# A change to a kernel

A Trainium2 kernel in raw Bass. Each change is traced through the code before it is run; then its result is given, and at the end why.

## The inputs

From the reference program:

~~~python
kernel_name = 'mk_flamingo_gated_d1_seqx_r4_0f1a32'
~~~

The reference program's inputs, by name, type and shape:

~~~text
x: float32 [2, 1024, 256]
ctx_1024: float32 [2, 77, 256]
g_xattn: float32 [1]
g_ffn: float32 [1]
L0_xattn_Wq: float32 [256, 256]
L0_xattn_bq: float32 [256]
L0_xattn_Wk: float32 [256, 256]
L0_xattn_bk: float32 [256]
L0_xattn_Wv: float32 [256, 256]
L0_xattn_bv: float32 [256]
L0_xattn_Wo: float32 [256, 256]
L0_xattn_bo: float32 [256]
L0_ffn_w_gate: float32 [704, 256]
L0_ffn_w_up: float32 [704, 256]
L0_ffn_w_down: float32 [256, 704]
~~~

## The kernel

This version passes the check below. Parts that the changes do not touch are left out, as marked.

~~~python
from contextlib import ExitStack
import numpy as np
import concourse.bass as bass
from concourse import mybir
F32 = mybir.dt.float32
F32R = mybir.dt.float32r
BF16 = mybir.dt.bfloat16
U16 = mybir.dt.uint16
ALU = mybir.AluOpType
ACT = mybir.ActivationFunctionType
AX = mybir.AxisListType
P = 128
B, L, D = 2, 1024, 256
S = 77
NH, HD = 16, 16
I = 704
BLK = 16
KC = D // P
TILES = B * L // P
HPC = P // HD
GH = 4
NG = NH // GH
GW = GH * S
SC = (NH * S + P - 1) // P
SLOTS = 3
VW = HD + 1
JW = 256
JS = [min(JW, I - j * JW) for j in range((I + JW - 1) // JW)]
NJ = len(JS)
HC = (I + P - 1) // P
XB, HB = D // BLK, I // BLK
EPS = 1e-5
C0 = 1.5 * 2.0 ** 22
BELOW_1 = 1.0 - 2.0 ** -24
FIRST_LOOP, TRIPS = 5, 4
def head_base(c):
    return min(c * P // S, NH - SLOTS)
def constants():
    ident = np.eye(P, dtype=np.float32)
    row = np.arange(P)
    kmask = (row[:, None] // HD == np.arange(HPC)[None, :]).astype(np.float32)
# ... lines 42 to 47 left out
def build(nc, x, ctx, g_x, g_f, Wq, bq, Wk, bk, Wv, bv, Wo, bo, Wg, Wu, Wd, ident_c, kmask_c, vmask_c, out):
    with ExitStack() as st:
        def sb(name, shape, dt=F32):
            return st.enter_context(nc.sbuf_tensor(name, shape, dt))
        def sem(name):
            return st.enter_context(nc.semaphore(name))
        X = sb("X", [P, TILES * D])
        ident = sb("ident", [P, P])
        kmask = sb("kmask", [P, HPC])
        vblk = sb("vblk", [P, B, SC, SLOTS * VW])
        wq = sb("wq", [P, KC, D])
        wk = sb("wk", [P, KC, D])
# ... lines 60 to 67 stand in the diff
        gbo = sb("gbo", [P, D])
        gates = sb("gates", [P, 2])
        tg = sb("tg", [P, 2])
        mhalf = sb("mhalf", [P, 1])
        eps = sb("eps", [P, 1])
        below1 = sb("below1", [P, 1])
# ... lines 74 to 80 stand in the diff
        kh = sb("kh", [P, B, KC, HPC * S], F32R)
        kl = sb("kl", [P, B, KC, HPC * S], F32R)
        wgh = sb("wgh", [P, KC, 2 * I], F32R)
        wgl = sb("wgl", [P, KC, 2 * I], F32R)
        wdT = sb("wdT", [P, HC, D])
        PIECES = [("gu", 0, 4), ("gu", 4, 4), ("gu", 8, 3), ("dn", 0, 1), ("dn", 1, 1)]
# ... lines 87 to 97 stand in the diff
        rstd1 = sb("rstd1", [P, 2])
        xn = sb("xn", [P, 2, D])
        xnT = sb("xnT", [P, 2, KC * P])
        qh = sb("qh", [P, 2, KC, P], F32R)
        ql = sb("ql", [P, 2, KC, P], F32R)
        negmax = sb("negmax", [P, 2, NH])
        probs = sb("probs", [P, 2, SC * P])
# ... lines 105 to 128 left out
        ha = sb("ha", [P, 2, I])
        hc = sb("hc", [P, 2, I], BF16)
        hq = sb("hq", [P, 2, HC * P])
        hT = sb("hT", [P, 2, HC * P])
        psS = [st.enter_context(nc.psum_tensor(f"psS{b}", [P, 512], F32)) for b in range(2)]
# ... lines 134 to 144 stand in the diff
        (q_st, q_mv, q_ve, q_rstd, q_xn, q_xg, q_xnT, q_xnTs, q_q, q_hi, q_lo) = [
            sem(n) for n in ("q_st", "q_mv", "q_ve", "q_rstd", "q_xn", "q_xg", "q_xnT", "q_xnTs", "q_q", "q_hi", "q_lo")]
        s_sc, s_mx, s_ex = sem("s_sc"), sem("s_mx"), sem("s_ex")
        (b_pT, b_pTs, b_pv, b_rc, b_at, b_atT, b_atTs, b_wo, b_x1, b_st, b_mv, b_ve, b_rstd, b_xn, b_max,
         b_scale, b_inv, b_a, b_c, b_cb, b_t, b_r, b_q) = [
            sem(n) for n in ("b_pT", "b_pTs", "b_pv", "b_rc", "b_at", "b_atT", "b_atTs", "b_wo", "b_x1",
# ... lines 151 to 158 left out
        def done(eng, s, per, n, k=None):
            if not isinstance(n, int) or n >= 0:
# ... lines 161 to 164 left out
        def free(eng, *readers):
# ... lines 166 to 171 stand in the diff
            return ap.rearrange("p (b k) -> p b k", k=BLK)
        def per_block(ap, nb):
            return ap.unsqueeze(2).to_broadcast([P, nb, BLK])
        def run(eng, iteration):
            for i in range(-1, FIRST_LOOP):
# ... lines 177 to 182 left out
        def wpiece(k):
            kind, a, m = PIECES[k]
            at = a * D if kind == "gu" else 2 * I * D // P + a * I
            w = m * (D if kind == "gu" else I)
            return at, w, w // BLK
        W_BANKS = [(k, lo, min(lo + 4 * P, 2 * I)) for lo in range(0, 2 * I, 4 * P) for k in range(KC)]
        def w_parts(lo, hi):
            cuts = []
            for up in range(2):
                for j in range(NJ):
                    r = up * I + j * JW
                    cuts.append((r, r + JS[j], 2 * JW * j + up * JS[j]))
            return [(max(a, lo), min(e, hi), to + max(a, lo) - a) for a, e, to in cuts if max(a, lo) < min(e, hi)]
        block = st.enter_context(nc.Block())
# ... lines 197 to 214 stand in the diff
                if live(n):
                    done(sp, d_out, 1, n)
                    if isinstance(n, int):
                        dst = ov[:, n // 2, b, :]
                    else:
                        dst = ov[:, bass.ds(n // 2, 1), b, :].rearrange("p t d -> p (t d)")
                    sp.dma_start(dst, Xt(n)).then_inc(d_st, 16)
            run(sp, iteration)
# ... lines 223 to 277 stand in the diff
                    done(act, b_pT, 3, n - 2)
                for k in range(GH):
                    hd = g * GH + k
                    ins = act.activation(probs[:, p, hd * S:(hd + 1) * S], psS[g % 2][:, k * S:(k + 1) * S],
                                         ACT.Exp, bias=negmax[:, p, hd:hd + 1])
                ins.then_inc(s_ex, 1)
            def tanh(n, p, j):
                done(act, c_gu, NJ, n, j + 1)
                act.activation(th[:, (p + j) % 2, 0:JS[j]], psG[(p + j) % 2][:, 0:JS[j]], ACT.Tanh,
                               scale=0.5).then_inc(c_th, 1)
            def iteration(i, par):
# ... lines 289 to 294 left out
                if live(i - 1):
                    n = i - 1
                    done(act, b_pT, 3, n, 2)
                    act.activation(pT[:, pb, 4 * P:8 * P], psT[0][:, :], ACT.Copy).then_inc(b_pTs, 1)
                    done(act, b_pT, 3, n, 3)
                    act.activation(pT[:, pb, 8 * P:], psT[1][:, 0:2 * P], ACT.Copy).then_inc(b_pTs, 1)
                if live(i):
                    exps(i, ps, 0)
                if live(i + 1):
                    n = i + 1
                    done(act, q_q, 1, n)
# ... lines 306 to 312 stand in the diff
                    done(act, c_gu, NJ, n - 2)
                    act.activation(xqh[:, pc].rearrange("p k t -> p (k t)"), psT[0][:, 0:KC * P],
                                   ACT.Copy).then_inc(c_hi, 1)
                if live(i - 3):
                    n = i - 3
                    done(act, d_a, 1, n)
                    done(act, d_r, 1, n - 2)
# ... lines 320 to 325 stand in the diff
                    n = i - 1
                    done(act, b_atT, 1, n)
                    done(act, b_wo, 1, n - 2)
# ... lines 329 to 334 stand in the diff
                    done(act, b_pT, 3, i, 1)
# ... lines 336 to 341 stand in the diff
                    n = i - 3
                    done(act, d_hT, 2, n, 1)
                    done(act, d_dn, 1, n - 2)
# ... lines 345 to 421 stand in the diff
                done_apart(dve, q_st, 1, n)
                dve.bn_aggr(mv1[:, p], st1[:, p]).then_inc(q_mv, 1)
            def norm_q_apply(n, p):
                done(dve, q_rstd, 1, n)
                done(dve, q_xnT, 1, n - 2)
                dve.tensor_scalar(xn[:, p], Xt(n), mv1[:, p, 0:1], rstd1[:, p:p + 1], ALU.subtract,
                                  ALU.mult).then_inc(q_xn, 1)
# ... lines 429 to 516 left out
            def iteration(i, par):
                pq, ps, pb, pc, pd = [(par + k) % 2 for k in (1, 0, 1, 0, 1)]
                if live(i - 2):
                    x_a(i - 2)
                if live(i - 4):
                    n = i - 4
                    done(dve, d_dn, 1, n)
                    dve.scalar_tensor_tensor(out=Xt(n), in0=psO[1][:, 0:D], scalar=tg[:, 1:2], in1=Xt(n),
# ... lines 525 to 536 stand in the diff
                    norm_q_stats(i + 2, ps)
# ... lines 538 to 543 left out
                if live(i + 1):
                    n = i + 1
# ... lines 546 to 552 stand in the diff
                    done(dve, c_hi, 1, n)
# ... lines 554 to 559 stand in the diff
                    norm_q_apply(i + 2, ps)
                if live(i - 3):
                    h_floor(i - 3, pd)
                if live(i - 1):
                    n = i - 1
                    o = psO[1][:, 0:NH * VW].rearrange("p (h v) -> p h v", v=VW)
# ... lines 566 to 569 left out
                if live(i - 1):
                    done(dve, b_rc, 1, n)
                    done(dve, b_atT, 1, n - 2)
                    dve.tensor_tensor(att[:, pb].rearrange("p (h v) -> p h v", v=HD), o[:, :, 0:HD],
                                      rsum[:, pb].unsqueeze(2).to_broadcast([P, NH, HD]), ALU.mult).then_inc(b_at, 1)
                if live(i - 2):
# ... lines 576 to 581 stand in the diff
                if live(i - 1):
# ... lines 583 to 604 left out
                if live(i - 2):
# ... lines 606 to 648 stand in the diff
                    pool.tensor_tensor(ha[:, pd], hc[:, pd], ha[:, pd], ALU.subtract).then_inc(d_r, 1)
                    done(pool, d_r, 1, n)
                    done(pool, d_hT, 2, n - 2)
                    pool.tensor_tensor(blocks(hq[:, pd, 0:I], HB), blocks(ha[:, pd], HB), per_block(hs[:, pd], HB),
                                       ALU.mult).then_inc(d_q, 1)
                if live(i - 1):
                    rstd(b_mv, b_ve, b_rstd, b_xn, mv2, ve2, rstd2, i - 1, pb)
                if live(i - 2):
                    n = i - 2
                    done(pool, d_inv, 1, n)
                    pool.tensor_tensor(hr[:, pc], hr[:, pc], below1[:, :].to_broadcast([P, HB]), ALU.mult).then_inc(d_hr, 1)
                    done(pool, d_hr, 1, n)
# ... lines 661 to 677 stand in the diff
            def mm3(o, ah, al, bh, bl, first, last):
# ... lines 679 to 735 stand in the diff
                    done(pe, s_ex, NG, n - 1, g + 3)
                k, at = g // 2, (g % 2) * GW
                mm3(psS[g % 2][:, 0:GW], qh[:, p, k], ql[:, p, k], kh[:, p, k, at:at + GW], kl[:, p, k, at:at + GW],
# ... lines 739 to 761 left out
            def iteration(i, par):
# ... lines 763 to 775 left out
                if live(i - 1):
                    free(pe, (q_xnTs, 1, i + 1, 1), (d_hTs, 2, i - 4, 2))
                    turn(psT[1], probs[:, pb, 8 * P:], 2).then_inc(b_pT, 1)
                if live(i + 1):
# ... lines 780 to 782 left out
                    for m in range(KC):
                        for k in range(KC):
# ... lines 785 to 790 stand in the diff
                    values(i - 1, pb, 0, SC // 2)
                if live(i - 2):
                    n = i - 2
                    done(pe, b_q, 1, n)
                    free(pe, (b_pTs, 3, i - 1, 2), (d_hTs, 2, i - 4, 1))
# ... lines 796 to 805 stand in the diff
                    free(pe, (b_pTs, 3, n, 3))
                    turn(psT[1], att[:, pb], KC).then_inc(b_atT, 1)
                if live(i - 2):
# ... lines 809 to 820 stand in the diff
                    free(pe, (c_lo, 1, i - 2, 1), (b_pTs, 3, i - 1, 2))
                    turn(psT[0], probs[:, ps], 4).then_inc(b_pT, 1)
                if live(i - 2):
                    gate_up(i - 2, pc, 2)
                if live(i - 3):
# ... lines 826 to 828 left out
                    turn(psT[0], hq[:, pd], 4).then_inc(d_hT, 1)
                    free(pe, (b_atTs, 1, i - 1, 1), (d_hTs, 2, i - 4, 2))
                    turn(psT[1], hq[:, pd, 4 * P:], 2).then_inc(d_hT, 1)
                    done(pe, d_hTs, 2, n)
                    free(pe, (b_at, 1, i - 1, 1), (d_out, 1, i - 4, 1))
                    for c in range(HC):
                        m = min(P, I - c * P)
# ... lines 836 to 847 stand in the diff
# ... lines 848 to 860 left out
~~~

## The check

Each version is built for the chip and then run in the instruction-level simulator with its race detector on. The run must end, and the outputs must be finite and agree with the reference within bounds. A version can fail by a data race, a semaphore race, a deadlock, NaN or inf, wrong values, a read of memory that it has not written, or a refusal by the build. The simulator fills memory that was never written with NaN and refuses most reads of bytes that still belong to an earlier tile.

## Change 1, to the kernel above

~~~diff
--- before.py
+++ after.py
@@ -60,8 +60,8 @@
         wv = sb("wv", [P, KC, D])
         wo = sb("wo", [P, KC, D])
         bqc = sb("bqc", [P, KC])
-        bqs = sb("bqs", [P, KC])
         bkc = sb("bkc", [P, KC])
+        bks = sb("bks", [P, KC])
         bvr = sb("bvr", [1, D])
         ones = sb("ones", [1, P])
         bo_b = sb("bo_b", [P, D])
@@ -74,7 +74,8 @@
         scratch = sb("scratch", [P, 1])
         ctxs = sb("ctxs", [S, B, D])
         ctxT = sb("ctxT", [P, KC, B, S])
-        ctxR = sb("ctxR", [P, B, KC, SC * P])
+        rows = sb("rows", [S, SLOTS * S])
+        vs = sb("vs", [S, B, D])
         kT = sb("kT", [P, KC, B * S])
         kTh = sb("kTh", [P, KC, B * S], F32R)
         kTl = sb("kTl", [P, KC, B * S])
@@ -87,11 +88,11 @@
         GU_PIECES = 3
         WMAX = 4 * D
         wraw = sb("wraw", [P, 2 * I * D // P + KC * I])
-        wa = sb("wa", [P, WMAX])
-        wc = sb("wc", [P, WMAX], BF16)
-        wm = sb("wm", [P, WMAX // BLK])
-        ws = sb("ws", [P, WMAX // BLK])
-        wr = sb("wr", [P, WMAX // BLK])
+        wa = sb("wa", [P, 2, WMAX])
+        wc = sb("wc", [P, 2, WMAX], BF16)
+        wm = sb("wm", [P, 2, WMAX // BLK])
+        ws = sb("ws", [P, 2, WMAX // BLK])
+        wr = sb("wr", [P, 2, WMAX // BLK])
         st1 = sb("st1", [P, 2, 6])
         mv1 = sb("mv1", [P, 2, 2])
         ve1 = sb("ve1", [P, 2])
@@ -134,11 +135,14 @@
         psG = [st.enter_context(nc.psum_tensor(f"psG{b}", [P, 512], F32)) for b in range(2)]
         psT = [st.enter_context(nc.psum_tensor(f"psT{b}", [P, 512], F32)) for b in range(2)]
         psO = [st.enter_context(nc.psum_tensor(f"psO{b}", [P, 512], F32)) for b in range(2)]
-        l_x = [sem(f"l_x{k}") for k in range(4)]
-        l_ctx, l_attw, l_small, l_wg, l_wd = sem("l_ctx"), sem("l_attw"), sem("l_small"), sem("l_wg"), sem("l_wd")
-        (s_fill, s_cT, s_cTs, s_rep, s_kT, s_kTs, s_ksp, s_kb, s_kbp, s_v, s_vb, s_tg, s_gbo, s_wqs) = [
-            sem(n) for n in ("s_fill", "s_cT", "s_cTs", "s_rep", "s_kT", "s_kTs", "s_ksp", "s_kb", "s_kbp", "s_v",
-                             "s_vb", "s_tg", "s_gbo", "s_wqs")]
+        X_PAIRS = [0, 1, 2, 4, TILES // 2]
+        l_x = [sem(f"l_x{k}") for k in range(len(X_PAIRS) - 1)]
+        (l_ctx, l_ident, l_wk, l_wq, l_wv, l_wo, l_vmask, l_bk, l_gates, l_bq, l_kmask, l_bv, l_bo, l_gate, l_up,
+         l_down) = [sem(n) for n in ("l_ctx", "l_ident", "l_wk", "l_wq", "l_wv", "l_wo", "l_vmask", "l_bk", "l_gates",
+                                     "l_bq", "l_kmask", "l_bv", "l_bo", "l_gate", "l_up", "l_down")]
+        (s_fill, s_const, s_rows, s_cT, s_cTs, s_kT, s_kTs, s_ksp, s_kh, s_kl, s_v, s_vs, s_vr, s_vb, s_tg, s_gbo,
+         s_bks) = [sem(n) for n in ("s_fill", "s_const", "s_rows", "s_cT", "s_cTs", "s_kT", "s_kTs", "s_ksp", "s_kh",
+                                    "s_kl", "s_v", "s_vs", "s_vr", "s_vb", "s_tg", "s_gbo", "s_bks")]
         (w_max, w_scale, w_inv, w_a, w_c, w_cb, w_t, w_r, w_q, w_T, w_hi, w_lo, w_dT, w_ds) = [
             sem(n) for n in ("w_max", "w_scale", "w_inv", "w_a", "w_c", "w_cb", "w_t", "w_r", "w_q", "w_T", "w_hi",
                              "w_lo", "w_dT", "w_ds")]
@@ -166,6 +170,8 @@
             for s, per, n, k in readers:
                 if live(n):
                     return done(eng, s, per, n, k)
+        def early(i, k):
+            return isinstance(i, int) and i == k
         def Xt(n):
             return X[:, n * D:(n + 1) * D] if isinstance(n, int) else X[:, bass.ds(n * D, D)]
         def blocks(ap, nb):
@@ -197,18 +203,23 @@
         @block.sync
         def _(sp):
             sp.dma_start(ctxs[:, :, :], ctx.rearrange("b s d -> s b d")).then_inc(l_ctx, 16)
-            sp.dma_start(ident[:, :], ident_c).then_inc(l_ctx, 16)
+            sp.dma_start(ident[:, :], ident_c).then_inc(l_ident, 16)
             xv = x.rearrange("b (t p) d -> p t b d", p=P)
             Xv = X[:, :].rearrange("p (t b d) -> p t b d", b=B, d=D)
-            sp.dma_start(wk[:, :, :], Wk.rearrange("(k p) n -> p k n", p=P)).then_inc(l_attw, 16)
+            def load_x(k):
+                a, e = X_PAIRS[k:k + 2]
+                for b in range(B):
+                    sp.dma_start(Xv[:, a:e, b], xv[:, a:e, b]).then_inc(l_x[k], 16)
+            sp.dma_start(wk[:, :, :], Wk.rearrange("(k p) n -> p k n", p=P)).then_inc(l_wk, 16)
+            load_x(0)
+            sp.dma_start(wq[:, :, :], Wq.rearrange("(k p) n -> p k n", p=P)).then_inc(l_wq, 16)
+            sp.dma_start(wv[:, :, :], Wv.rearrange("(k p) n -> p k n", p=P)).then_inc(l_wv, 16)
+            load_x(1)
             for b in range(B):
-                sp.dma_start(Xv[:, 0:2, b], xv[:, 0:2, b]).then_inc(l_x[0], 16)
-            sp.dma_start(wq[:, :, :], Wq.rearrange("(k p) n -> p k n", p=P)).then_inc(l_attw, 16)
-            sp.dma_start(wv[:, :, :], Wv.rearrange("(k p) n -> p k n", p=P)).then_inc(l_attw, 16)
-            for k in range(1, 4):
-                for b in range(B):
-                    sp.dma_start(Xv[:, 2 * k:2 * k + 2, b], xv[:, 2 * k:2 * k + 2, b]).then_inc(l_x[k], 16)
-            sp.dma_start(wo[:, :, :], Wo.rearrange("(k p) n -> p k n", p=P)).then_inc(l_attw, 16)
+                sp.dma_start(vblk[:, b].rearrange("p c v -> p (c v)"), vmask_c).then_inc(l_vmask, 16)
+            sp.dma_start(wo[:, :, :], Wo.rearrange("(k p) n -> p k n", p=P)).then_inc(l_wo, 16)
+            for k in range(2, len(l_x)):
+                load_x(k)
             ov = out.rearrange("b (t p) d -> p t b d", p=P)
             def iteration(i, par):
                 n, b = i - 4, par
@@ -223,55 +234,55 @@
             sp.wait_ge(d_st, 16 * TILES)
         @block.scalar
         def _(act):
-            act.dma_start(kmask[:, :], kmask_c).then_inc(l_small, 16)
-            act.dma_start(bkc[:, :], bk.rearrange("(k p) -> p k", p=P), allow_slow_non_contiguous=True).then_inc(l_small, 16)
-            act.dma_start(bqc[:, :], bq.rearrange("(k p) -> p k", p=P), allow_slow_non_contiguous=True).then_inc(l_small, 16)
-            act.dma_start(bvr[:, :], bv.rearrange("(a d) -> a d", a=1)).then_inc(l_small, 16)
-            act.dma_start(bo_b[:, :], bo.rearrange("(a d) -> a d", a=1).to_broadcast([P, D])).then_inc(l_small, 16)
-            act.dma_start(gates[:, 0:1], g_x.rearrange("(a d) -> a d", a=1).to_broadcast([P, 1])).then_inc(l_small, 16)
-            act.dma_start(gates[:, 1:2], g_f.rearrange("(a d) -> a d", a=1).to_broadcast([P, 1])).then_inc(l_small, 16)
-            for b in range(B):
-                act.dma_start(vblk[:, b].rearrange("p c v -> p (c v)"), vmask_c).then_inc(l_small, 16)
+            act.dma_start(bkc[:, :], bk.rearrange("(k p) -> p k", p=P), allow_slow_non_contiguous=True).then_inc(l_bk, 16)
+            act.dma_start(kmask[:, :], kmask_c).then_inc(l_kmask, 16)
+            act.dma_start(bqc[:, :], bq.rearrange("(k p) -> p k", p=P), allow_slow_non_contiguous=True).then_inc(l_bq, 16)
+            act.dma_start(gates[:, 0:1], g_x.rearrange("(a d) -> a d", a=1).to_broadcast([P, 1])).then_inc(l_gates, 16)
+            act.dma_start(gates[:, 1:2], g_f.rearrange("(a d) -> a d", a=1).to_broadcast([P, 1])).then_inc(l_gates, 16)
             NC = I // P
             R = I - NC * P
             gv = wraw[:, 0:2 * I * D // P].rearrange("p (c d) -> p c d", d=D)
-            act.dma_start(gv[:, 0:NC], Wg[0:NC * P, :].rearrange("(c p) d -> p c d", p=P)).then_inc(l_wg, 16)
-            act.dma_start(gv[0:R, NC], Wg[NC * P:I, :]).then_inc(l_wg, 16)
-            act.dma_start(gv[R:P, NC], Wu[0:P - R, :]).then_inc(l_wg, 16)
-            act.dma_start(gv[:, NC + 1:], Wu[P - R:I, :].rearrange("(c p) d -> p c d", p=P)).then_inc(l_wg, 16)
+            act.dma_start(gv[:, 0:NC], Wg[0:NC * P, :].rearrange("(c p) d -> p c d", p=P)).then_inc(l_gate, 16)
+            act.dma_start(bo_b[:, :], bo.rearrange("(a d) -> a d", a=1).to_broadcast([P, D])).then_inc(l_bo, 16)
+            act.dma_start(bvr[:, :], bv.rearrange("(a d) -> a d", a=1)).then_inc(l_bv, 16)
+            act.dma_start(gv[0:R, NC], Wg[NC * P:I, :]).then_inc(l_up, 16)
+            act.dma_start(gv[R:P, NC], Wu[0:P - R, :]).then_inc(l_up, 16)
+            act.dma_start(gv[:, NC + 1:], Wu[P - R:I, :].rearrange("(c p) d -> p c d", p=P)).then_inc(l_up, 16)
             act.dma_start(wraw[:, 2 * I * D // P:].rearrange("p (m h) -> p m h", m=KC),
-                          Wd.rearrange("(m p) h -> p m h", p=P)).then_inc(l_wd, 16)
-            act.wait_ge(l_small, 16 * 9)
-            act.activation(tg[:, 0:1], gates[:, 0:1], ACT.Tanh).then_inc(s_tg, 1)
-            act.activation(tg[:, 1:2], gates[:, 1:2], ACT.Tanh).then_inc(s_tg, 1)
+                          Wd.rearrange("(m p) h -> p m h", p=P)).then_inc(l_down, 16)
             act.wait_ge(s_cT, 1)
             act.activation(ctxT[:, :, :, :].rearrange("p k b s -> p (k b s)"), psT[0][:, 0:KC * B * S],
                            ACT.Copy).then_inc(s_cTs, 1)
             act.wait_ge(s_kT, 1)
+            act.wait_ge(s_bks, 1)
             for k in range(KC):
                 act.activation(kT[:, k], psT[1][:, k * B * S:(k + 1) * B * S], ACT.Identity,
-                               bias=bkc[:, k:k + 1]).then_inc(s_kTs, 1)
+                               bias=bks[:, k:k + 1], scale=0.25).then_inc(s_kTs, 1)
+            act.wait_ge(l_gates, 32)
+            act.activation(tg[:, :], gates[:, :], ACT.Tanh).then_inc(s_tg, 1)
+            def values_out(b):
+                act.wait_ge(s_v, b + 1)
+                act.activation(vs[:, b], psO[1][0:S, b * D:(b + 1) * D], ACT.Copy).then_inc(s_vs, 1)
             def weights_c(k):
                 at, w, nb = wpiece(k)
                 act.wait_ge(w_a, k + 1)
-                if k >= 1:
-                    act.wait_ge(w_r, k)
-                act.activation(wc[:, 0:w], wa[:, 0:w], ACT.Copy, scale=2.0 ** 22).then_inc(w_c, 1)
-            def weights_hi():
-                for t, (k, lo, hi) in enumerate(W_BANKS):
-                    act.wait_ge(w_T, t + 1)
-                    for r0, r1, to in w_parts(lo, hi):
-                        ins = act.activation(wgh[:, k, to:to + r1 - r0], psT[t % 2][:, r0 - lo:r1 - lo], ACT.Copy)
-                    ins.then_inc(w_hi, 1)
-            def weights_down():
-                for t in range(HC // 2):
-                    act.wait_ge(w_dT, t + 1)
-                    full = min(2, I // P - 2 * t)
-                    ins = act.activation(wdT[:, 2 * t:2 * t + full, :].rearrange("p c n -> p (c n)"),
-                                         psT[t % 2][:, 0:full * D], ACT.Copy)
-                    if full < 2:
-                        ins = act.activation(wdT[0:I % P, 2 * t + 1, :], psT[t % 2][0:I % P, D:2 * D], ACT.Copy)
-                    ins.then_inc(w_ds, 1)
+                if k >= 2:
+                    act.wait_ge(w_r, k - 1)
+                act.activation(wc[:, k % 2, 0:w], wa[:, k % 2, 0:w], ACT.Copy, scale=2.0 ** 22).then_inc(w_c, 1)
+            def weights_hi(t):
+                k, lo, hi = W_BANKS[t]
+                act.wait_ge(w_T, t + 1)
+                for r0, r1, to in w_parts(lo, hi):
+                    ins = act.activation(wgh[:, k, to:to + r1 - r0], psG[t % 2][:, r0 - lo:r1 - lo], ACT.Copy)
+                ins.then_inc(w_hi, 1)
+            def weights_down(t):
+                act.wait_ge(w_dT, t + 1)
+                full = min(2, I // P - 2 * t)
+                ins = act.activation(wdT[:, 2 * t:2 * t + full, :].rearrange("p c n -> p (c n)"),
+                                     psG[t % 2][:, 0:full * D], ACT.Copy)
+                if full < 2:
+                    ins = act.activation(wdT[0:I % P, 2 * t + 1, :], psG[t % 2][0:I % P, D:2 * D], ACT.Copy)
+                ins.then_inc(w_ds, 1)
             def exps(n, p, g):
                 done(act, s_mx, NG, n, g + 1)
                 if g == 0:
@@ -306,7 +317,11 @@
                     done(act, s_sc, NG, n - 2)
                     for k in range(KC):
                         act.activation(qh[:, pq, k], psO[0][:, k * P:(k + 1) * P], ACT.Identity,
-                                       bias=bqs[:, k:k + 1]).then_inc(q_hi, 1)
+                                       bias=bqc[:, k:k + 1]).then_inc(q_hi, 1)
+                if early(i, -1):
+                    for b in range(B):
+                        values_out(b)
+                    weights_c(0)
                 if live(i - 2):
                     n = i - 2
                     done(act, c_xT, 1, n)
@@ -320,6 +335,15 @@
                     act.activation(hc[:, pd], ha[:, pd], ACT.Copy, scale=2.0 ** 22).then_inc(d_c, 1)
                 if live(i):
                     exps(i, ps, 1)
+                if early(i, 0):
+                    weights_c(1)
+                if early(i, 1):
+                    weights_hi(0)
+                    weights_hi(1)
+                    weights_c(3)
+                if early(i, 2):
+                    for t in range(HC // 2):
+                        weights_down(t)
                 if live(i - 2):
                     tanh(i - 2, pc, 0)
                 if live(i - 1):
@@ -329,6 +353,12 @@
                     act.activation(attT[:, pb], psT[1][:, 0:KC * P], ACT.Copy).then_inc(b_atTs, 1)
                 if live(i):
                     exps(i, ps, 2)
+                if early(i, 0):
+                    weights_c(2)
+                if early(i, 1):
+                    weights_hi(2)
+                    weights_hi(3)
+                    weights_c(4)
                 if live(i - 2):
                     tanh(i - 2, pc, 1)
                 if live(i):
@@ -336,6 +366,9 @@
                     done(act, b_pv, 1, i - 2)
                     act.activation(pT[:, ps, 0:4 * P], psT[0][:, :], ACT.Copy).then_inc(b_pTs, 1)
                     exps(i, ps, 3)
+                if early(i, 1):
+                    weights_hi(4)
+                    weights_hi(5)
                 if live(i - 2):
                     tanh(i - 2, pc, 2)
                 if live(i - 3):
@@ -345,77 +378,80 @@
                     act.activation(hT[:, pd, 0:4 * P], psT[0][:, :], ACT.Copy).then_inc(d_hTs, 1)
                     done(act, d_hT, 2, n, 2)
                     act.activation(hT[:, pd, 4 * P:], psT[1][:, 0:2 * P], ACT.Copy).then_inc(d_hTs, 1)
-            act.wait_ge(s_wqs, 2)
-            for k in range(len(PIECES)):
-                weights_c(k)
-            weights_hi()
-            weights_down()
+            act.wait_ge(l_bq, 16)
             run(act, iteration)
         @block.vector
         def _(dve):
             dve.memset(ones[:, :], 1.0).then_inc(s_fill, 1)
             dve.memset(probs[:, :, NH * S:], 0.0).then_inc(s_fill, 1)
             dve.memset(hq[:, :, I:], 0.0).then_inc(s_fill, 1)
-            dve.wait_ge(s_tg, 2)
-            dve.tensor_scalar(gbo[:, :], bo_b[:, :], tg[:, 0:1], None, ALU.mult).then_inc(s_gbo, 1)
-            dve.tensor_scalar(bqs[:, :], bqc[:, :], 0.25, None, ALU.mult).then_inc(s_wqs, 1)
-            dve.wait_ge(l_attw, 16 * 4)
-            dve.tensor_scalar(wq[:, :, :], wq[:, :, :], 0.25, None, ALU.mult).then_inc(s_wqs, 1)
-            dve.wait_ge(s_kTs, KC)
-            dve.tensor_copy(kTh[:, :, :], kT[:, :, :]).then_inc(s_ksp, 1)
-            dve.wait_ge(s_ksp, 1)
-            dve.tensor_tensor(kTl[:, :, :], kT[:, :, :], kTh[:, :, :].bitcast(F32), ALU.subtract).then_inc(s_ksp, 1)
-            dve.wait_ge(s_ksp, 2)
-            for b in range(B):
+            dve.wait_ge(l_bk, 16)
+            dve.tensor_scalar(bks[:, :], bkc[:, :], 0.25, None, ALU.mult).then_inc(s_bks, 1)
+            dve.wait_ge(l_ident, 16)
+            dve.tensor_copy(rows[:, :].rearrange("p (j s) -> p j s", s=S),
+                            ident[0:S, 0:S].unsqueeze(1).to_broadcast([S, SLOTS, S])).then_inc(s_rows, 1)
+            def keys(b):
                 for k in range(KC):
-                    mask = kmask[:, :].unsqueeze(2).to_broadcast([P, HPC, S])
-                    for dst, src in ((kh, kTh[:, :, :].bitcast(F32)), (kl, kTl[:, :, :])):
-                        ins = dve.tensor_tensor(dst[:, b, k].rearrange("p (h s) -> p h s", s=S),
-                                                src[:, k, b * S:(b + 1) * S].unsqueeze(1).to_broadcast([P, HPC, S]),
-                                                mask, ALU.mult)
-                ins.then_inc(s_kb, 1)
-            for b in range(B):
-                dve.wait_ge(s_v, b + 1)
+                    ins = dve.tensor_tensor(kh[:, b, k].rearrange("p (h s) -> p h s", s=S),
+                                            kTh[:, k, b * S:(b + 1) * S].bitcast(F32).unsqueeze(1).to_broadcast([P, HPC, S]),
+                                            kmask[:, :].unsqueeze(2).to_broadcast([P, HPC, S]), ALU.mult)
+                ins.then_inc(s_kh, 1)
+            def values_mask(b):
+                dve.wait_ge(s_vr, b + 1)
+                dve.wait_ge(l_vmask, 32)
                 v4 = vblk[:, b].rearrange("p c (h v) -> p c h v", v=VW)[:, :, :, 0:HD]
-                dve.tensor_tensor(v4, psO[b][:, 0:SC * SLOTS * HD].rearrange("p (c h v) -> p c h v", h=SLOTS, v=HD),
+                dve.tensor_tensor(v4, psG[b][:, 0:SC * SLOTS * HD].rearrange("p (c h v) -> p c h v", h=SLOTS, v=HD),
                                   v4, ALU.mult).then_inc(s_vb, 1)
             def weights_scale(k):
                 at, w, nb = wpiece(k)
-                dve.wait_ge(l_wg, 16 * 4)
-                dve.wait_ge(l_wd, 16)
-                dve.tensor_reduce(wm[:, 0:nb], blocks(wraw[:, at:at + w], nb), AX.X, ALU.max,
+                if k == 0:
+                    dve.wait_ge(l_gate, 16)
+                elif k == 1:
+                    dve.wait_ge(l_up, 16 * 3)
+                elif k == GU_PIECES:
+                    dve.wait_ge(l_down, 16)
+                m, sc, r = wm[:, k % 2, 0:nb], ws[:, k % 2, 0:nb], wr[:, k % 2, 0:nb]
+                dve.tensor_reduce(m, blocks(wraw[:, at:at + w], nb), AX.X, ALU.max,
                                   apply_absolute_value=True).then_inc(w_max, 1)
                 dve.wait_ge(w_max, k + 1)
-                if k >= 1:
-                    dve.wait_ge(w_q, k)
-                dve.tensor_scalar(ws[:, 0:nb], wm[:, 0:nb], 1.0 / 6.0, 1e-12, ALU.mult, ALU.max).then_inc(w_scale, 1)
+                if k >= 2:
+                    dve.wait_ge(w_q, k - 1)
+                dve.tensor_scalar(sc, m, 1.0 / 6.0, 1e-12, ALU.mult, ALU.max).then_inc(w_scale, 1)
                 dve.wait_ge(w_scale, k + 1)
-                dve.reciprocal(wm[:, 0:nb], ws[:, 0:nb]).then_inc(w_inv, 1)
+                dve.reciprocal(m, sc).then_inc(w_inv, 1)
                 dve.wait_ge(w_inv, 2 * k + 1)
-                if k >= 1:
-                    dve.wait_ge(w_a, k)
-                dve.tensor_scalar(wr[:, 0:nb], wm[:, 0:nb], BELOW_1, None, ALU.mult).then_inc(w_inv, 1)
-            def weights_round(k):
+                if k >= 2:
+                    dve.wait_ge(w_a, k - 1)
+                dve.tensor_scalar(r, m, BELOW_1, None, ALU.mult).then_inc(w_inv, 1)
+            def weights_bits(k):
                 at, w, nb = wpiece(k)
                 dve.wait_ge(w_c, k + 1)
-                bits = wc[:, 0:w].bitcast(U16)
+                bits = wc[:, k % 2, 0:w].bitcast(U16)
                 dve.tensor_scalar(bits, bits, 0x7F80, 0x0040, ALU.bitwise_and, ALU.bitwise_or).then_inc(w_cb, 1)
+            def weights_add(k):
+                at, w, nb = wpiece(k)
                 dve.wait_ge(w_cb, k + 1)
-                dve.scalar_tensor_tensor(out=wa[:, 0:w], in0=wc[:, 0:w], scalar=C0, in1=wa[:, 0:w], op0=ALU.max,
-                                         op1=ALU.add).then_inc(w_t, 1)
+                dve.scalar_tensor_tensor(out=wa[:, k % 2, 0:w], in0=wc[:, k % 2, 0:w], scalar=C0,
+                                         in1=wa[:, k % 2, 0:w], op0=ALU.max, op1=ALU.add).then_inc(w_t, 1)
+            def weights_sub(k):
+                at, w, nb = wpiece(k)
                 dve.wait_ge(w_t, k + 1)
-                dve.scalar_tensor_tensor(out=wa[:, 0:w], in0=wc[:, 0:w], scalar=C0, in1=wa[:, 0:w], op0=ALU.max,
-                                         op1=ALU.subtract).then_inc(w_r, 1)
-            def weights_lo():
-                for t, (k, lo, hi) in enumerate(W_BANKS):
-                    dve.wait_ge(w_hi, t + 1)
-                    for r0, r1, to in w_parts(lo, hi):
-                        ins = dve.tensor_tensor(wgl[:, k, to:to + r1 - r0], psT[t % 2][:, r0 - lo:r1 - lo],
-                                                wgh[:, k, to:to + r1 - r0].bitcast(F32), ALU.subtract)
-                    ins.then_inc(w_lo, 1)
+                dve.scalar_tensor_tensor(out=wa[:, k % 2, 0:w], in0=wc[:, k % 2, 0:w], scalar=C0,
+                                         in1=wa[:, k % 2, 0:w], op0=ALU.max, op1=ALU.subtract).then_inc(w_r, 1)
+            def weights_round(k):
+                weights_bits(k)
+                weights_add(k)
+                weights_sub(k)
+            def weights_lo(t):
+                k, lo, hi = W_BANKS[t]
+                dve.wait_ge(w_hi, t + 1)
+                for r0, r1, to in w_parts(lo, hi):
+                    ins = dve.tensor_tensor(wgl[:, k, to:to + r1 - r0], psG[t % 2][:, r0 - lo:r1 - lo],
+                                            wgh[:, k, to:to + r1 - r0].bitcast(F32), ALU.subtract)
+                ins.then_inc(w_lo, 1)
             def norm_q_stats(n, p):
-                for k in range(4):
-                    if isinstance(n, int) and n in (4 * k, FIRST_LOOP + 1):
+                for k in range(len(l_x)):
+                    if isinstance(n, int) and n in (2 * X_PAIRS[k], FIRST_LOOP + 1):
                         dve.wait_ge(l_x[k], 32)
                 dve.bn_stats(st1[:, p], Xt(n)).then_inc(q_st, 1)
             def norm_q_mean(n, p):
@@ -525,12 +561,24 @@
                                              op0=ALU.mult, op1=ALU.add).then_inc(d_out, 1)
                 if live(i - 2):
                     x_c(i - 2)
+                if early(i, 0):
+                    keys(1)
+                    weights_bits(0)
                 if live(i):
                     maxima(i, ps, 0)
+                if early(i, 0):
+                    weights_add(0)
+                if early(i, 1):
+                    weights_round(2)
                 if live(i - 2):
                     x_bits(i - 2)
                 if live(i):
                     maxima(i, ps, 1)
+                if early(i, 0):
+                    weights_sub(0)
+                    values_mask(0)
+                    values_mask(1)
+                    weights_scale(2)
                 if live(i - 2):
                     x_add(i - 2)
                 if live(i + 2):
@@ -546,7 +594,7 @@
                     done(dve, q_hi, KC, n)
                     for k in range(KC):
                         dve.scalar_tensor_tensor(out=ql[:, pq, k], in0=psO[0][:, k * P:(k + 1) * P],
-                                                 scalar=bqs[:, k:k + 1], in1=qh[:, pq, k].bitcast(F32), op0=ALU.add,
+                                                 scalar=bqc[:, k:k + 1], in1=qh[:, pq, k].bitcast(F32), op0=ALU.add,
                                                  op1=ALU.subtract).then_inc(q_lo, 1)
                 if live(i - 2):
                     n = i - 2
@@ -554,6 +602,16 @@
                     dve.tensor_tensor(xql[:, pc].rearrange("p k t -> p (k t)"), psT[0][:, 0:KC * P],
                                       xqh[:, pc].rearrange("p k t -> p (k t)").bitcast(F32),
                                       ALU.subtract).then_inc(c_lo, 1)
+                if early(i, -1):
+                    dve.wait_ge(s_tg, 1)
+                    dve.wait_ge(l_bo, 16)
+                    dve.tensor_scalar(gbo[:, :], bo_b[:, :], tg[:, 0:1], None, ALU.mult).then_inc(s_gbo, 1)
+                    weights_scale(1)
+                if early(i, 0):
+                    weights_round(1)
+                if early(i, 1):
+                    weights_lo(0)
+                    weights_lo(1)
                 if live(i - 3):
                     h_bits(i - 3, pd)
                 if live(i + 2):
@@ -576,6 +634,13 @@
                     gated(i - 2, pc, 0)
                 if live(i):
                     maxima(i, ps, 2)
+                if early(i, 0):
+                    weights_scale(3)
+                if early(i, 1):
+                    weights_round(3)
+                    weights_lo(2)
+                    weights_lo(3)
+                    weights_scale(4)
                 if live(i - 2):
                     hidden(i - 2, pc, 0)
                     gated(i - 2, pc, 1)
@@ -606,43 +671,77 @@
                     h_inv(i - 2, pc)
                 if live(i - 1):
                     x_inv(i - 1)
+                if early(i, 1):
+                    weights_lo(4)
+                    weights_lo(5)
+                    weights_round(4)
             norm_q_stats(0, 0)
             norm_q_mean(0, 0)
+            dve.wait_ge(s_kTs, KC)
+            dve.tensor_copy(kTh[:, :, :], kT[:, :, :]).then_inc(s_ksp, 1)
             norm_q_apply(0, 0)
-            for k in range(len(PIECES)):
-                weights_scale(k)
-                weights_round(k)
-            weights_lo()
+            dve.wait_ge(s_ksp, 1)
+            dve.tensor_tensor(kTl[:, :, :], kT[:, :, :], kTh[:, :, :].bitcast(F32), ALU.subtract).then_inc(s_ksp, 1)
+            dve.wait_ge(l_kmask, 16)
+            keys(0)
+            weights_scale(0)
+            dve.wait_ge(l_bq, 16)
             run(dve, iteration)
         @block.gpsimd
         def _(pool):
-            pool.memset(ctxR[:, :, :, NH * S:], 0.0).then_inc(s_rep, 1)
-            pool.memset(mhalf[:, :], -0.5).then_inc(s_rep, 1)
-            pool.memset(eps[:, :], EPS).then_inc(s_rep, 1)
-            pool.memset(below1[:, :], BELOW_1).then_inc(s_rep, 1)
-            pool.wait_ge(s_cTs, 1)
-            for b in range(B):
-                for k in range(KC):
-                    ins = pool.tensor_copy(ctxR[:, b, k, 0:NH * S].rearrange("p (h s) -> p h s", s=S),
-                                           ctxT[:, k, b].unsqueeze(1).to_broadcast([P, NH, S]))
-                ins.then_inc(s_rep, 1)
-            pool.wait_ge(s_rep, 4 + B)
-            pool.wait_ge(s_gbo, 1)
+            pool.memset(mhalf[:, :], -0.5).then_inc(s_const, 1)
+            pool.memset(eps[:, :], EPS).then_inc(s_const, 1)
+            pool.memset(below1[:, :], BELOW_1).then_inc(s_const, 1)
+            pool.wait_ge(s_const, 3)
             def rstd(s_in, s_ve, s_out, s_used, mv, ve, out_, n, p):
                 done(pool, s_in, 1, n)
                 pool.tensor_tensor(ve[:, p:p + 1], mv[:, p, 1:2], eps[:, :], ALU.add).then_inc(s_ve, 1)
                 done(pool, s_ve, 1, n)
                 done(pool, s_used, 1, n - 2)
                 pool.tensor_tensor(out_[:, p:p + 1], ve[:, p:p + 1], mhalf[:, :], ALU.pow).then_inc(s_out, 1)
+            def keys_lo(b):
+                for k in range(KC):
+                    ins = pool.tensor_tensor(kl[:, b, k].rearrange("p (h s) -> p h s", s=S),
+                                             kTl[:, k, b * S:(b + 1) * S].unsqueeze(1).to_broadcast([P, HPC, S]),
+                                             kmask[:, :].unsqueeze(2).to_broadcast([P, HPC, S]), ALU.mult)
+                ins.then_inc(s_kl, 1)
+            def weights_a(k):
+                at, w, nb = wpiece(k)
+                pool.wait_ge(w_inv, 2 * k + 2)
+                if k >= 2:
+                    pool.wait_ge(w_q, k - 1)
+                pool.tensor_tensor(blocks(wa[:, k % 2, 0:w], nb), blocks(wraw[:, at:at + w], nb),
+                                   per_block(wr[:, k % 2, 0:nb], nb), ALU.mult).then_inc(w_a, 1)
+            def weights_q(k):
+                at, w, nb = wpiece(k)
+                pool.wait_ge(w_r, k + 1)
+                pool.tensor_tensor(blocks(wraw[:, at:at + w], nb), blocks(wa[:, k % 2, 0:w], nb),
+                                   per_block(ws[:, k % 2, 0:nb], nb), ALU.mult).then_inc(w_q, 1)
             def add_bias(n):
                 done(pool, q_xn, 1, n)
                 pool.tensor_tensor(Xt(n), Xt(n), gbo[:, :], ALU.add).then_inc(q_xg, 1)
             def iteration(i, par):
                 pq, ps, pb, pc, pd = [(par + k) % 2 for k in (1, 0, 1, 0, 1)]
                 if live(i + 1):
-                    add_bias(i + 1)
+                    if not early(i, -1):
+                        add_bias(i + 1)
                 if live(i + 2):
                     rstd(q_mv, q_ve, q_rstd, q_xn, mv1, ve1, rstd1, i + 2, ps)
+                if early(i, -1):
+                    weights_a(0)
+                    keys_lo(1)
+                    pool.wait_ge(s_gbo, 1)
+                    add_bias(i + 1)
+                    weights_a(1)
+                if early(i, 0):
+                    weights_q(0)
+                    weights_a(2)
+                    weights_q(1)
+                if early(i, 1):
+                    weights_a(3)
+                    weights_q(2)
+                    weights_q(3)
+                    weights_a(4)
                 if live(i - 3):
                     n = i - 3
                     done(pool, d_t, 1, n)
@@ -661,17 +760,12 @@
                     done(pool, d_q, 1, n - 2)
                     pool.tensor_tensor(blocks(ha[:, pc], HB), blocks(h[:, pc], HB), per_block(hr[:, pc], HB),
                                        ALU.mult).then_inc(d_a, 1)
+                if early(i, 1):
+                    weights_q(4)
             rstd(q_mv, q_ve, q_rstd, q_xn, mv1, ve1, rstd1, 0, 0)
-            for k in range(len(PIECES)):
-                at, w, nb = wpiece(k)
-                pool.wait_ge(w_inv, 2 * k + 2)
-                if k >= 1:
-                    pool.wait_ge(w_q, k)
-                pool.tensor_tensor(blocks(wa[:, 0:w], nb), blocks(wraw[:, at:at + w], nb), per_block(wr[:, 0:nb], nb),
-                                   ALU.mult).then_inc(w_a, 1)
-                pool.wait_ge(w_r, k + 1)
-                pool.tensor_tensor(blocks(wraw[:, at:at + w], nb), blocks(wa[:, 0:w], nb), per_block(ws[:, 0:nb], nb),
-                                   ALU.mult).then_inc(w_q, 1)
+            pool.wait_ge(s_ksp, 2)
+            pool.wait_ge(l_kmask, 16)
+            keys_lo(0)
             run(pool, iteration)
         @block.tensor
         def _(pe):
@@ -679,57 +773,59 @@
                 pe.matmul(o, ah, bh, start=first, stop=False)
                 pe.matmul(o, ah, bl, start=False, stop=False)
                 return pe.matmul(o, al, bh, start=False, stop=last)
-            pe.wait_ge(l_ctx, 32)
+            pe.wait_ge(l_ctx, 16)
+            pe.wait_ge(l_ident, 16)
             for k in range(KC):
                 for b in range(B):
                     at = (k * B + b) * S
                     ins = pe.transpose(psT[0][:, at:at + S], ctxs[:, b, k * P:(k + 1) * P], ident[0:S, 0:S])
             ins.then_inc(s_cT, 1)
             pe.wait_ge(s_cTs, 1)
-            pe.wait_ge(l_attw, 16 * 4)
+            pe.wait_ge(l_wk, 16)
             for m in range(KC):
                 for k in range(KC):
                     ins = pe.matmul(psT[1][:, m * B * S:(m + 1) * B * S], wk[:, k, m * P:(m + 1) * P],
                                     ctxT[:, k].rearrange("p b s -> p (b s)"), start=(k == 0), stop=(k == KC - 1))
             ins.then_inc(s_kT, 1)
-            pe.wait_ge(l_small, 16 * 9)
-            pe.wait_ge(s_fill, 3)
-            for b in range(B):
-                pe.wait_ge(s_rep, 5 + b)
+            def values_in(b):
+                o = psO[1][0:S, b * D:(b + 1) * D]
+                for k in range(KC):
+                    pe.matmul(o, ctxT[:, k, b], wv[:, k, :], start=(k == 0), stop=False)
+                pe.matmul(o, ones[:, 0:S], bvr[:, :], start=False, stop=True).then_inc(s_v, 1)
+            def values_rows(b):
                 for c in range(SC):
-                    hb = head_base(c) * HD
-                    o = psO[b][:, c * SLOTS * HD:(c + 1) * SLOTS * HD]
+                    hb, r = head_base(c) * HD, c * P % S
+                    ins = pe.matmul(psG[b][:, c * SLOTS * HD:(c + 1) * SLOTS * HD], rows[:, r:r + P],
+                                    vs[:, b, hb:hb + SLOTS * HD], start=True, stop=True)
+                ins.then_inc(s_vr, 1)
+            def weights_T(t):
+                k, lo, hi = W_BANKS[t]
+                pe.wait_ge(w_q, lo // (4 * P) + 1)
+                if t >= 2:
+                    pe.wait_ge(w_lo, t - 1)
+                for r in range(lo, hi, P):
+                    at = r // P * D + k * P
+                    ins = pe.transpose(psG[t % 2][:, r - lo:r - lo + P], wraw[:, at:at + P], ident[:, :])
+                ins.then_inc(w_T, 1)
+            def weights_dT(t):
+                pe.wait_ge(w_q, len(PIECES))
+                if t < 2:
+                    pe.wait_ge(w_lo, len(W_BANKS) - 1 + t)
+                else:
+                    pe.wait_ge(w_ds, t - 1)
+                for c in range(2 * t, 2 * t + 2):
+                    m = min(P, I - c * P)
                     for k in range(KC):
-                        pe.matmul(o, ctxR[:, b, k, c * P:(c + 1) * P], wv[:, k, hb:hb + SLOTS * HD], start=(k == 0),
-                                  stop=False)
-                    ins = pe.matmul(o, ones[:, :], bvr[:, hb:hb + SLOTS * HD], start=False, stop=True)
-                ins.then_inc(s_v, 1)
-            def weights_T():
-                pe.wait_ge(w_q, GU_PIECES)
-                pe.wait_ge(s_kTs, KC)
-                for t, (k, lo, hi) in enumerate(W_BANKS):
-                    if t >= 2:
-                        pe.wait_ge(w_lo, t - 1)
-                    for r in range(lo, hi, P):
-                        at = r // P * D + k * P
-                        ins = pe.transpose(psT[t % 2][:, r - lo:r - lo + P], wraw[:, at:at + P], ident[:, :])
-                    ins.then_inc(w_T, 1)
-                pe.wait_ge(w_q, len(PIECES))
-                for t in range(HC // 2):
-                    if t < 2:
-                        pe.wait_ge(w_lo, len(W_BANKS) - 1 + t)
-                    else:
-                        pe.wait_ge(w_ds, t - 1)
-                    for c in range(2 * t, 2 * t + 2):
-                        m = min(P, I - c * P)
-                        for k in range(KC):
-                            at = 2 * I * D // P + k * I + c * P
-                            to = (c - 2 * t) * D + k * P
-                            ins = pe.transpose(psT[t % 2][0:m, to:to + P], wraw[:, at:at + m], ident[:, :])
-                    ins.then_inc(w_dT, 1)
+                        at = 2 * I * D // P + k * I + c * P
+                        to = (c - 2 * t) * D + k * P
+                        ins = pe.transpose(psG[t % 2][0:m, to:to + P], wraw[:, at:at + m], ident[:, :])
+                ins.then_inc(w_dT, 1)
             def scores(n, p, g):
                 if g == 0:
                     done(pe, q_lo, KC, n)
+                    if early(n, p):
+                        pe.wait_ge(s_kh, p + 1)
+                        pe.wait_ge(s_kl, p + 1)
                 if g >= 2:
                     done(pe, s_ex, NG, n, g - 1)
                 else:
@@ -785,6 +881,20 @@
                             ins = pe.matmul(psO[0][:, m * P:(m + 1) * P], wq[:, k, m * P:(m + 1) * P],
                                             xnT[:, pq, k * P:(k + 1) * P], start=(k == 0), stop=(k == KC - 1))
                     ins.then_inc(q_q, 1)
+                if early(i, -1):
+                    pe.wait_ge(l_wv, 16)
+                    pe.wait_ge(l_bv, 16)
+                    pe.wait_ge(s_fill, 3)
+                    for b in range(B):
+                        values_in(b)
+                    pe.wait_ge(s_rows, 1)
+                    for b in range(B):
+                        pe.wait_ge(s_vs, b + 1)
+                        values_rows(b)
+                if early(i, 1):
+                    pe.wait_ge(s_vb, B)
+                    weights_T(0)
+                    weights_T(1)
                 if live(i - 1):
                     done(pe, b_pTs, 3, i - 1)
                     free(pe, (d_out, 1, i - 4, 1), (b_at, 1, i - 2, 1))
@@ -796,10 +906,17 @@
                     turn(psT[0], xq[:, pc], KC).then_inc(c_xT, 1)
                 if live(i - 1):
                     values(i - 1, pb, SC // 2, SC).then_inc(b_pv, 1)
+                if early(i, 2):
+                    for t in range(HC // 2):
+                        weights_dT(t)
+                    pe.wait_ge(w_ds, HC // 2)
                 if live(i - 2):
                     gate_up(i - 2, pc, 0)
                 if live(i):
                     scores(i, ps, 2)
+                if early(i, 1):
+                    weights_T(2)
+                    weights_T(3)
                 if live(i - 1):
                     n = i - 1
                     done(pe, b_at, 1, n)
@@ -809,12 +926,17 @@
                     gate_up(i - 2, pc, 1)
                 if live(i - 1):
                     n = i - 1
+                    if early(n, 0):
+                        pe.wait_ge(l_wo, 16)
                     done(pe, b_atTs, 1, n)
                     free(pe, (q_lo, KC, i + 1, KC), (b_x1, 1, i - 2, 1))
                     for k in range(KC):
                         ins = pe.matmul(psO[0][:, 0:D], attT[:, pb, k * P:(k + 1) * P], wo[:, k, :], start=(k == 0),
                                         stop=(k == KC - 1))
                     ins.then_inc(b_wo, 1)
+                if early(i, 1):
+                    weights_T(4)
+                    weights_T(5)
                 if live(i):
                     scores(i, ps, 3)
                     done(pe, s_ex, NG, i, 2)
@@ -836,12 +958,8 @@
                         ins = pe.matmul(psO[1][:, 0:D], hT[0:m, pd, c * P:(c + 1) * P], wdT[0:m, c, :],
                                         start=(c == 0), stop=(c == HC - 1))
                     ins.then_inc(d_dn, 1)
-            weights_T()
-            pe.wait_ge(s_wqs, 2)
-            pe.wait_ge(s_kb, B)
-            pe.wait_ge(s_vb, B)
-            pe.wait_ge(w_lo, len(W_BANKS))
-            pe.wait_ge(w_ds, HC // 2)
+            pe.wait_ge(s_kTs, KC)
+            pe.wait_ge(l_wq, 16)
             run(pe, iteration)
 _INS = ["x", "ctx_1024", "g_xattn", "g_ffn", "L0_xattn_Wq", "L0_xattn_bq", "L0_xattn_Wk", "L0_xattn_bk",
         "L0_xattn_Wv", "L0_xattn_bv", "L0_xattn_Wo", "L0_xattn_bo", "L0_ffn_w_gate", "L0_ffn_w_up", "L0_ffn_w_down"]
~~~

### Trace

1. Hunks in order.
 - SBUF: `bqs` becomes `bks`; `ctxR` becomes `rows` [77, 231] and `vs` [77, 2, 256]. `wa`, `wc`, `wm`, `ws`, `wr` gain a parity dimension.
 - Semaphores: the shared load counters split into one per load group. `s_const`, `s_rows`, `s_kh`, `s_kl`, `s_vs`, `s_vr`, `s_bks` are added.
 - `early(i, k)` is added.
 - SP: loads are reordered by `X_PAIRS`, and `vblk` moves here.
 - ACT: the 0.25 scale moves onto `kT`; `values_out`, `weights_c/hi/down` move into iterations -1..2; `psG` replaces `psT` for weights.
 - DVE: `keys`, `values_mask`, split `weights_*`, spread over the prologue and iterations -1..1.
 - Pool: `keys_lo`, `weights_a`, `weights_q` spread over the prologue and -1..1; `add_bias(0)` is delayed.
 - PE: `values_in` to `psO[1]`, `values_rows` and `weights_T/dT` to `psG`.

2. Does the scale still reach the scores? `bias=bks[:, k:k + 1], scale=0.25` gives 0.25·(xWk) + 0.25·bk, because ACTIVATE computes func(scale·in + bias). `qh` and `ql` now use the unscaled `bqc` and an unscaled `wq`. The product is unchanged. `bks` is written by DVE after `l_bk`, and ACT waits `s_bks` 1. ACT and DVE both wait `l_bq` before `run`. This closes.

3. Are `rows` indices in bounds? `r = c * P % S` is at most 76, and 76+128 = 204 is within 231. Column r+i is one-hot at (c·128+i) mod 77, the row the old `ctxR` held. SC is 10, and 10·48 = 480 columns fit one `psG` bank. `vs[:, b, hb:hb+48]` has hb at most 13·16 = 208, ending at 256. Closed by those sums.

4. Are load waits complete? `l_up` has three DMAs and waits 48; `l_vmask` two and 32; `l_gates` two and 32; each `l_x[k]` two and 32. Pairs [0,1,2,4,8] give waits at n = 0, 2, 4, and all of them at n = 6, before the symbolic loop. Every wait is on a full total, so no partial DMA count is used.

5. Is `psO[1]` shared in time? `values_in(0)` increments `s_v`, then PE goes straight to `values_in(1)` in the same bank, columns 256..511, partitions 0..76. ACT meanwhile passes `act.wait_ge(s_v, b + 1)` with b = 0 and reads columns 0..255. Nothing orders that read against `values_in(1)`. By the Trainium skill's PSUM page, two engines in one bank and quadrant at once collide, even on disjoint columns. The bytes do not overlap, so whether it is reported depends on whether the detector works by bank and on timing. It stays a possible fault at i = -1.

6. Is `psG` handed over safely? `values_rows` fills it at i = -1; DVE reads it in `values_mask`; PE waits `s_vb` B before `weights_T(0)`. Then `weights_T(t)` waits `w_lo` t-1, `weights_dT` waits `w_lo` 5+t or `w_ds` t-1, and PE waits `w_ds` 3 before `gate_up(0)`. Each reuse has its reader's count.

7. Are the parity buffers safe? For piece 2, `ws[0]` is rewritten after `w_q` >= 1, `wr[0]` after `w_a` >= 1, `wc[0]` after `w_r` >= 1, and `wa[0]` after `w_q` >= 1. The data is guarded. The new question is whether the `w_q` wait can be met where it now stands.

8. DVE at i = 0, in printed order: `keys(1)`, `weights_bits(0)`, `maxima(0)`, `weights_add(0)`, `maxima(1)`, `weights_sub(0)`, `values_mask(0)`, `values_mask(1)`, `weights_scale(2)`, and only then `norm_q_stats(i + 2, ps)` with n = 2. Inside `weights_scale(2)`, `if k >= 2: dve.wait_ge(w_q, k - 1)` waits `w_q` >= 1.

9. Who gives `w_q` its first count? Only `weights_q`, on Pool, and `weights_q(0)` stands at `if early(i, 0):`. Pool at i = 0 runs `add_bias(1)`, then `rstd(q_mv, q_ve, q_rstd, q_xn, mv1, ve1, rstd1, i + 2, ps)` with n = 2, and only then `weights_q(0)`. The first line of `rstd` is `done(pool, s_in, 1, n)`, here on `q_mv` for tile 2.

10. Could `q_mv` for tile 2 come earlier? Its increment is `dve.bn_aggr(mv1[:, p], st1[:, p]).then_inc(q_mv, 1)`, after `done_apart(dve, q_st, 1, n)`. Tile 0 is counted in the prologue and tile 1 at i = -1, so `q_mv` is 2. Tile 2's statistics are issued at i = 0 after `weights_scale(2)`. The body of `done` is partly left out, but its uses ask for tile n's result, a third count here.

11. The cycle is therefore: DVE holds at `w_q` >= 1 in `weights_scale(2)`; Pool holds at tile 2's `q_mv` in `rstd`. DVE's `norm_q_stats(2)` is behind the first wait, and Pool's `weights_q(0)` behind the second. Each queue is in order, and neither semaphore has another incrementer. DMA timing cannot break it.

12. Is i = 0 reached? At i = -1 Pool runs `rstd` for tile 1 before `weights_a(0)`. DVE's `norm_q_stats(1)` precedes `weights_scale(1)`, and piece 1 skips the `w_q` wait. ACT's `values_out` follows `qh`, and PE supplies `q_q` before `values_in`. Iteration -1 therefore has no such cycle. At i = 0 `weights_c(0)` is already done, `weights_sub(0)` is reachable, and `w_r` reaches 1 while Pool is still held.

13. Later places, briefly: at i = 1 Pool again runs `rstd` before its weight pieces, and DVE's `weights_round(2)` stands before tile 3's statistics. It needs `w_c` 3, thus `w_a` 3, which Pool would have given at i = 0. No second cycle is needed for the failure.

14. Ranking: the DVE–Pool cycle at i = 0 holds on every schedule. The shared `psO[1]` bank at i = -1 comes earlier, but it is only possible, since its bytes are disjoint. The forecast is a hang with DVE on `w_q` and Pool on `q_mv`; a bank conflict report is the alternative.

Verdict before the run: it deadlocks (chance of passing: 3 in 100).

### Result

The version failed with a data race.

~~~text
PsumBankConflict: PSUM bank conflict (core 0): Activation READ(psO1) and the earlier PE WRITE(psO1) both use PSUM bank 7, partitions 0-31, and nothing orders them: the earlier instruction is PE instruction #19 and engine Activation is only synchronized with PE instructions through #17.
Prior Instruction I-2230 :  PE Matmult out=[dt.float32@psO1_set+256:[[512, 77], [1, 256]]] in=[dt.float32@wv_set+256:[[512, 128], [1, 256]], dt.float32@ctxT_set+231:[[308, 128], [1, 77]]] start_tensor_calc=False stop_tensor_calc=False tile_size=(128, 128) tile_position=(0, 0) 
Current Instruction I-159 : ACT Activation wait:S[s_v]>=1 out=[dt.float32@vs_set:[[512, 77], [1, 256]]] in=[dt.float32@psO1_set:[[512, 77], [1, 256]], 0, 1, 0] func=ActivationFunctionType.Copy  update:S[s_vs]++1
  Fi
~~~

## Trying a fix

Step 5 found it: in bank 7 (psO1), I-159 is the read `values_out(0)` with `S[s_v]>=1`, and I-2230, at column 256, belongs to `values_in(1)`. The read must wait for both groups. The message is cut. The deadlock of steps 8 to 11 is mended too.

~~~diff
--- before.py
+++ after.py
@@ -262,5 +262,5 @@
             act.activation(tg[:, :], gates[:, :], ACT.Tanh).then_inc(s_tg, 1)
             def values_out(b):
-                act.wait_ge(s_v, b + 1)
+                act.wait_ge(s_v, B)
                 act.activation(vs[:, b], psO[1][0:S, b * D:(b + 1) * D], ACT.Copy).then_inc(s_vs, 1)
             def weights_c(k):
@@ -726,4 +726,6 @@
                     if not early(i, -1):
                         add_bias(i + 1)
+                if early(i, 0):
+                    weights_q(0)
                 if live(i + 2):
                     rstd(q_mv, q_ve, q_rstd, q_xn, mv1, ve1, rstd1, i + 2, ps)
@@ -735,5 +737,4 @@
                     weights_a(1)
                 if early(i, 0):
-                    weights_q(0)
                     weights_a(2)
                     weights_q(1)
~~~

`s_v` reaches B without any help from ACT, and `values_rows` already waits `s_vs`, so the bank has one user at a time. On Pool, `weights_q(0)` now needs only `w_r` 1, which DVE gives before `weights_scale(2)`; `w_q` 1 then releases tile 2's statistics and `rstd`. The counts of iterations 0 to 2 were followed and close. The risk is an ordering in left-out lines that the first fault hid. Chance of passing: 82 in 100.

The patched version passed the check.

The pass confirms that the two repairs together clear the conflict and reach the end; neither was run alone, and the patched version was not run on a chip. The `s_v` line cures the bank fault and gives up only the overlap of the first copy with `values_in(1)`, which the shared bank forbids. Moving `weights_q(0)` ahead of tile 2's `rstd` opens the cycle and keeps the spread of the weight work. The read need not wait for both groups: PE could instead wait for `s_vs` 1 before `values_in(1)`, though that was not run. Nor does `s_v` reach B without any help from ACT: PE waits for ACT's `s_cTs` and `s_kTs` before `run`. ACT gives both, and `q_xnTs` 1, for which PE waits at i = -1, ahead of `values_out(0)`, so the new wait closes no cycle.

## Why change 1 failed

The rule is that of the Trainium skill's PSUM page: two engines are kept apart by bank and quadrant, so disjoint columns do not help. Before the change each `b` had its own bank, `psO[b]`, and `s_v` rose only after that bank's last matmul, so a wait for `b + 1` was enough.

The second fault has a rule of its own: two in-order queues deadlock when each waits for a count that the other gives only behind its own wait.

The repair's `act.wait_ge(s_v, B)` starts both copies after the second group's last matmul, and MATMULs complete in program order. That is a cure. On a chip, accesses that overlap in time raise `PSUM_COLLISION` and readers mostly get wrong data, so the result on a chip can be wrong.

The trace in hindsight. Step 5 found the exact pair and then demoted it: "It stays a possible fault at i = -1", depending on whether the detector works by bank and on timing. The check counts "a data race" among the failures and runs with the race detector on; a missing order is visible in the code without timing. Step 14 therefore ranked a fault at i = 0 above an unordered pair met at i = -1. Step 3 is also too broad where it says that each column of `rows` picks "the row the old `ctxR` held": the old `pool.memset(ctxR[:, :, :, NH * S:], 0.0)` made the last 48 of the 1280 columns zero, while `rows` picks real rows there. Neither fault came from this.

The second fault, in steps 8 to 11, stands in the printed order. No run showed it, since the conflict stopped the check first. The patched version does not have that order: `weights_q(0)` stands before tile 2's `rstd` on Pool, so `weights_scale(2)` can stay where it is.

To carry over. When two matmul groups share one PSUM bank and quadrant and a reader is released after the first, check that it also waits for the second, or that the second waits for the read; disjoint columns do not separate them, and an unordered pair counts as found without any timing argument.
